# A change to a kernel

A Trainium2 kernel in raw Bass for eight cores. Each change is traced through the code before it is run; then its result is given, and at the end why.

## The inputs

From the reference program:

~~~python
kernel_name = 'mk_seq_postln_d1_jaxref_1024_22cbdc'
def setup_inputs(seed: int = 0):
    np.random.seed(seed)
    _w = jnp.asarray
    def _L0_attn_setup():
        import jax, jax.numpy as jnp
        import numpy as np
        DIM = 1024
        NUM_HEADS = 16
        NUM_GROUPS = 8
        def grouped_linear(x, w, b):
            B, N, Cin = x.shape
            G = w.shape[0]
            xg = x.reshape(B, N, G, Cin // G)
            out = jnp.einsum('bngi,gio->bngo', xg, w)
            out = out.reshape(B, N, -1)
            if b is not None:
                out = out + b
            return out
        key = jax.random.key(seed)
        k1, k2, k3, k4 = jax.random.split(key, 4)
        G = NUM_GROUPS
        x = jax.random.normal(k1, (2, 2048, DIM), dtype=jnp.float32)
        w_qkv = jax.random.normal(k2, (G, DIM // G, 3 * DIM // G), dtype=jnp.float32) * (DIM // G) ** (-0.5)
        w_proj = jax.random.normal(k3, (G, DIM // G, DIM // G), dtype=jnp.float32) * (DIM // G) ** (-0.5)
        b_proj = jax.random.normal(k4, (DIM,), dtype=jnp.float32) * 0.02
        return {'x': x, 'w_qkv': w_qkv, 'w_proj': w_proj, 'b_proj': b_proj}
    _L0_attn_in = _L0_attn_setup()
    def _L0_ffn_setup():
        import jax, jax.numpy as jnp
        import numpy as np
        HIDDEN = 1024
        INNER = 4096
        def _weight_quant(w):
            scale = 1.0 / jnp.clip(jnp.mean(jnp.abs(w)), 1e-05)
            wq = jnp.clip(jnp.round(w * scale), -1.0, 1.0) / scale
            return w + jax.lax.stop_gradient(wq - w)
        def _act_quant(x):
            scale = 127.0 / jnp.clip(jnp.max(jnp.abs(x), axis=-1, keepdims=True), 1e-05)
            xq = jnp.clip(jnp.round(x * scale), -128.0, 127.0) / scale
            return x + jax.lax.stop_gradient(xq - x)
        def _bitlinear(x, w):
            return jnp.einsum('bsi,oi->bso', _act_quant(x), _weight_quant(w))
        key = jax.random.key(seed)
        k0, k1, k2, k3 = jax.random.split(key, 4)
        x = jax.random.normal(k0, (4, 2048, HIDDEN), dtype=jnp.float32)
        w_gate = jax.random.normal(k1, (INNER, HIDDEN), dtype=jnp.float32) / np.sqrt(HIDDEN)
        w_up = jax.random.normal(k2, (INNER, HIDDEN), dtype=jnp.float32) / np.sqrt(HIDDEN)
        w_down = jax.random.normal(k3, (HIDDEN, INNER), dtype=jnp.float32) / np.sqrt(INNER)
        return {'x': x, 'w_gate': w_gate, 'w_up': w_up, 'w_down': w_down}
    _L0_ffn_in = _L0_ffn_setup()
    _d = {
        "L0_attn_x": _L0_attn_in["x"],
        "L0_attn_w_qkv": _L0_attn_in["w_qkv"],
        "L0_attn_w_proj": _L0_attn_in["w_proj"],
        "L0_attn_b_proj": _L0_attn_in["b_proj"],
        "L0_ffn_w_gate": _L0_ffn_in["w_gate"],
        "L0_ffn_w_up": _L0_ffn_in["w_up"],
        "L0_ffn_w_down": _L0_ffn_in["w_down"],
    }
    _x0 = _d["L0_attn_x"]
    _d["L0_attn_x"] = jax.random.normal(jax.random.fold_in(jax.random.key(seed), 1), (8, 2048, 1024), dtype=_x0.dtype)
    del _x0
    return _d
~~~

## The kernel

This version passes the check below. Parts that the changes do not touch are left out, as marked.

~~~python
import contextlib
from collections import deque
import numpy as np
import concourse.bass as bass
import concourse.mybir as mybir
from concourse.bass_utils import run_bass_kernel_spmd
F32 = mybir.dt.float32
BF16 = mybir.dt.bfloat16
# ... lines 9 to 14 stand in the diff
C0 = 16.0
EPS = 1e-5
RND = 1536.0
BASE = 16512
LIMIT = 229344
class Sem:
    def __init__(self, ctx, nc, name):
# ... lines 22 to 24 left out
    def tok(self):
        return (self, self.n)
class Queue:
    def __init__(self, sem, attach):
        self.sem = sem
# ... lines 30 to 34 left out
        for tok in after:
# ... lines 36 to 44 left out
    def do(self, fn, *after, tick=True):
        need = self._needed(after)
        last = None
        if need and self.attach:
            last = need.pop()
        for s, v in need:
            self.ops.append((None, s.handle, v, None))
        if tick:
            self.sem.n += 1
        self.ops.append((fn, last, self.sem.handle if tick else None, 1))
        return (self.sem, self.sem.n) if tick else None
    def dma(self, sem, out, in_, *after, accum=None, transpose=False):
        for s, v in self._needed(after):
            self.ops.append((None, s.handle, v, None))
        sem.n += 16
        if transpose:
            fn = lambda e: e.dma_start_transpose(out, in_)
        elif accum is not None:
            fn = lambda e: e.dma_start(out, in_, accum_op=accum)
        else:
            fn = lambda e: e.dma_start(out, in_)
        self.ops.append((fn, None, sem.handle, 16))
        return (sem, sem.n)
# ... lines 68 to 70 left out
    def replay(self, e):
        for fn, a, b, n in self.ops:
# ... lines 73 to 76 left out
            if a is not None:
                ins.wait_op(a[0].handle, a[1], "sem-ge")
            if b is not None:
                ins.then_inc(b, n)
def build():
    nc = bass.Bass("TRN2", target_bir_lowering=False)
    ctx = contextlib.ExitStack()
    xT_d = nc.dram_tensor("xT", [8, 128, 2048], F32, kind="ExternalInput")
    x_d = nc.dram_tensor("x", [2048, 1024], F32, kind="ExternalInput")
    wqkv_d = nc.dram_tensor("wqkv", [128, 3072], F32, kind="ExternalInput")
    wproj_d = nc.dram_tensor("wproj", [128, 1024], F32, kind="ExternalInput")
    bproj_d = nc.dram_tensor("bproj", [1, 1024], F32, kind="ExternalInput")
    w_d = [nc.dram_tensor(n, [32, 128, 1024], F32, kind="ExternalInput")
           for n in ("wg", "wu", "wd")]
    y_d = nc.dram_tensor("y", [2048, 1024], F32, kind="ExternalOutput")
    k_s = nc.dram_tensor("k_s", [8, 128, 2048], BF16, kind="Internal")
    v_s = nc.dram_tensor("v_s", [8, 128, 3072], BF16, kind="Internal")
    q_s = nc.dram_tensor("q_s", [8, 128, 1024], BF16, kind="Internal")
    rd_s = nc.dram_tensor("rd_s", [32, 1024], F32, kind="Internal")
    at_s = nc.dram_tensor("at_s", [16, 128, 8, 128], BF16, kind="Internal")
    xp_s = nc.dram_tensor("xp_s", [2048, 1024], F32, kind="Internal")
    off = [BASE]
    def alloc(name, shape, dtype, at=None):
        nbytes = mybir.dt.size(dtype)
        for d in shape[1:]:
            nbytes *= d
        nbytes = (nbytes + 31) // 32 * 32
        if at is None:
            at = off[0]
# ... lines 106 to 115 stand in the diff
    Q_sb = [alloc(f"Q{i}", [128, 1024], BF16)[0] for i in range(2)]
    P_sb = [alloc(f"P{i}", [128, 1024], BF16)[0] for i in range(3)]
# ... lines 118 to 127 stand in the diff
        xqT.append(t_)
        if i == 0:
            QS, _ = alloc("QS", [128, 2, 1024], BF16, at=o_)
    T_sb = [alloc(f"T{i}", [128, 512], F32)[0] for i in range(2)]
    h_sb, hh_sb, h_o = [], [], []
    for i in range(2):
        t_, o_ = alloc(f"h{i}", [128, 4096], BF16)
        h_sb.append(t_)
        hh_sb.append(alloc(f"hh{i}", [128, 4096], FP16, at=o_)[0])
        h_o.append(o_)
    wqkv_sb, _ = alloc("wqkv_sb", [128, 3072], BF16, at=h_o[0])
    hqT, hqT_o = [], []
    for i in range(2):
        t_, o_ = alloc(f"hqT{i}", [128, 32, 128], BF16)
        hqT.append(t_)
        hqT_o.append(o_)
    Y2, Y2_o = [], []
    for i in range(2):
        t_, o_ = alloc(f"Y2{i}", [128, 1024], F32)
# ... lines 147 to 152 stand in the diff
    asum, _ = alloc("asum", [128, 96], F32)
    wst, _ = alloc("wst", [128, 24], F32)
    lnA, _ = alloc("lnA", [128, 32], F32)
    lnB, _ = alloc("lnB", [128, 32], F32)
    tsc, _ = alloc("tsc", [128, 16], F32)
    csc, _ = alloc("csc", [128, 16], F32)
    sdc, _ = alloc("sdc", [128, 16], F32)
# ... lines 160 to 165 stand in the diff
    def bank(i, n=1, lo=0):
        return ps[:, 512 * i + lo: 512 * (i + n)]
    sems = {}
    def sem(name):
        if name not in sems:
            sems[name] = Sem(ctx, nc, name)
        return sems[name]
    pe = Queue(sem("pe"), False)
    act = Queue(sem("act"), True)
    dve = Queue(sem("dve"), True)
    pool = Queue(sem("pool"), True)
    sp = Queue(sem("sp"), False)
    free = {i: [] for i in range(8)}
    t_ones = pool.do(lambda e: e.memset(ones[:, :], 1.0))
# ... lines 180 to 274 stand in the diff
        while budget[0] > 0 and not wdone[0]:
            nxt = next(wgen, None)
# ... lines 277 to 285 stand in the diff
    qs_free = [None, None]
    def qkv_unit(p, what, j):
        c = {"q": p, "k": 8 + p, "v": 16 + p}[what]
        g, co = c // 3, (c % 3) * 128
        b = 6 + unit[0] % 2
# ... lines 291 to 297 stand in the diff
                    ps[:, 512 * b + 128 * i:512 * b + 128 * (i + 1)],
                    xT_sb[:, g, 512 * j + 128 * i:512 * j + 128 * (i + 1)], wt,
                    start=True, stop=True), *pre, tick=(i == 3))
            dst = V_sb[buf][:, 4 * j:4 * j + 4, :].rearrange(
                "p k (a c) -> p k a c", a=3)[:, :, 0:3:2, :]
            src = bank(b).rearrange("p (k a c) -> p k a c", k=4, a=2)
            t = dve.do(lambda e: e.tensor_copy(dst, src), tp, last_pv.get(p - 2), vst.get(p - 2))
            vt[(p, j)] = t
            if j == 3:
                vst[p] = pool.dma(sem(f"vst{p}"), v_s[p],
                                  V_sb[buf][:, :, :].rearrange("p k c -> p (k c)"), t, t_v1[buf])
        else:
            tp = pe.do(lambda e: e.matmul(bank(b), wt, xT_sb[:, g, 512 * j:512 * j + 512],
                                          start=True, stop=True), *pre)
            if what == "k":
                t = dve.do(lambda e: e.tensor_copy(K_sb[buf][:, 512 * j:512 * j + 512], bank(b)),
                           tp, last_st.get(p - 2), kst.get(p - 2))
                kt[(p, j)] = t
                if j == 3:
                    kst[p] = pool.dma(sem(f"kst{p}"), k_s[p], K_sb[buf][:, :], t)
            elif j < 2:
                t = dve.do(lambda e: e.tensor_copy(Q_sb[buf][:, 512 * j:512 * j + 512], bank(b)),
                           tp, last_st.get(p - 2))
                qt[(p, j)] = t
            else:
                t = dve.do(lambda e: e.tensor_copy(QS[:, buf, 512 * (j - 2):512 * (j - 1)], bank(b)),
                           tp, qs_free[buf])
                if j == 3:
                    qst[p] = pool.dma(sem(f"qst{p}"), q_s[p], QS[:, buf, :], t)
                    qs_free[buf] = qst[p]
        free[b] = [t]
        t_qkv_last[0] = tp
    def qkv_units(p):
        for j in range(4):
            yield p, "k", j
            if j < 2:
                yield p, "q", j
            yield p, "v", j
        yield p, "q", 2
        yield p, "q", 3
    def load_pair(P):
        buf, p = P % 2, P % 8
        t = pool.dma(sem(f"kl{buf}"), K_sb[buf][:, :], k_s[p], kst[p], kst.get(P - 2), last_st[P - 2])
        tq = pool.dma(sem(f"ql{buf}"), Q_sb[buf][:, :], q_s[p], qst[p], last_st[P - 2])
        tv = pool.dma(sem(f"vl{buf}"), V_sb[buf][:, :, :].rearrange("p k c -> p (k c)"), v_s[p],
                      vst[p], vst.get(P - 2), last_pv[P - 2])
        for j in range(4):
            kt[(P, j)] = t
            vt[(P, j)] = tv
        qt[(P, 0)] = qt[(P, 1)] = tq
# ... lines 348 to 360 stand in the diff
        return P, qc, kc
    def emit_st(i):
        P, qc, kc = step_of(i)
        buf = P % 2
        sb = 2 * (i % 2)
        pre = (exp_tok.get(i - 2), kt[(P, kc // 4)], qt[(P, qc)])
        for h in range(2):
            lo = 64 * h
            t = pe.do(lambda e, lo=lo, h=h: e.matmul(
                bank(sb + h), K_sb[buf][lo:lo + 64, 128 * kc:128 * kc + 128],
                Q_sb[buf][lo:lo + 64, 512 * qc:512 * qc + 512],
                start=True, stop=True, tile_position=(lo, 0)), *pre, tick=(h == 1))
        st_tok[i] = t
        last_st[P] = t
        exp_tok[i] = act.do(lambda e: e.activation(
            P_sb[i % 3][:, :], bank(sb, 2), AF.Exp, bias=-C0, scale=0.125),
            pv_tok.get(i - 3), t)
        free[sb] = free[sb + 1] = [exp_tok[i]]
    def emit_pv(i):
        P, qc, kc = step_of(i)
        buf = P % 2
        for h in range(2):
            pre = [exp_tok[i], vt[(P, kc // 4)], t_v1[buf]]
            if kc == 0:
                pre.append(pv_free[h])
            t = pe.do(lambda e, h=h: e.matmul(
                bank(4 + h), V_sb[buf][:, kc, 64 * h:64 * h + 128], P_sb[i % 3][:, 512 * h:512 * h + 512],
# ... lines 388 to 395 stand in the diff
        last_pv[P] = t
        if kc == 15:
            norm(2 * P + qc, td)
    def norm(u, td):
# ... lines 400 to 406 stand in the diff
        t1 = pool.dma(s, R8[b][64:128, 0:8], U[0:1, 512:1024].rearrange("r (q c) -> r q c", c=8))
        def recip():
            t2 = dve.do(lambda e: e.reciprocal(R8[b][:, 8:16], R8[b][:, 0:8]), t1, r8_tok[b])
            t3 = pool.dma(sem(f"rds{b}"), rd_s[u].rearrange("(q c) -> q c", c=8), R8[b][:, 8:16], t2)
            r8_tok[b] = t3
            sr = sem(f"rb{b}")
            pool.dma(sr, RB[b][0:64, :], rd_s[u:u + 1, 0:512].broadcast_to([64, 512]), t3, rb_free[b])
# ... lines 414 to 424 stand in the diff
                ao_free[b] = t5
                at_tok[(p, qg)] = t5
            later.append((now[0] + 3, mult))
        later.append((now[0] + 3, recip))
    def run_later(force=False):
        again = True
        while again:
            again = False
            for n, (when, fn) in enumerate(later):
                if force or when <= now[0]:
                    later.pop(n)
                    fn()
# ... lines 437 to 459 stand in the diff
        while bg and left > 0:
            cost, fn = bg.popleft()
            left -= cost
            fn()
        bg_credit[0] = min(0.0, left)
    bg_credit = [0.0]
    xb_free = [[], []]
# ... lines 467 to 473 left out
    def load_tile(t):
        b = t % 2
        s = sem(f"xb{b}")
        t1 = pool.dma(s, XB[b][:, :], x_d[128 * t:128 * t + 128, :], *xb_free[b])
        xb_tok[t] = pool.dma(s, XB[b][:, :], bproj_d[0:1, :].broadcast_to([128, 1024]), t1,
                             accum=ALU.add)
    def load_at(t):
        b = t % 2
        atl_tok[t] = pool.dma(sem(f"atl{b}"), AT[b][:, :, :], at_s[t], at_free[b],
                              *[at_tok[(p, t // 4)] for p in range(8)])
# ... lines 484 to 490 left out
        for _ in range(3):
# ... lines 492 to 495 left out
    def ln_stats(ln, src, tok):
        box = {}
# ... lines 498 to 504 left out
    def proj_half(t, hf):
        b = t % 2
        bk = 6 + hf
        for j in range(4):
            g = 4 * hf + j
            tp = pe.do(lambda e, g=g, j=j: e.matmul(
# ... lines 511 to 514 left out
        td = dve.do(lambda e: e.tensor_tensor(XB[b][:, sl], bank(bk), XB[b][:, sl], ALU.add),
                    tp, xb_tok[t])
        free[bk] = [td]
        if hf == 0:
            ytok[0] = td
            return
        at_free[b] = tp
        y = XB[b]
        s0, s1, box = ln_stats(lnA, y, (ytok[0], td))
        bg.append((0.62, s0))
        bg.append((2.6, s1))
        def x0():
            box["x"] = dve.do(lambda e: e.tensor_scalar(y[:, :], y[:, :], lnA[:, 12:13], lnA[:, 14:15],
                                                        ALU.subtract, ALU.mult), box["t"])
            xp_tok[t] = sp.dma(sem(f"xps{b}"), xp_s[128 * t:128 * t + 128, :], y[:, :], box["x"])
        def x1():
            o = dve.do
            tt = o(lambda e: e.tensor_reduce(lnA[:, 16:17], y[:, :], AX.X, ALU.max,
# ... lines 533 to 541 stand in the diff
            tt = dve.do(lambda e: e.tensor_scalar(XQh[:, :], y[:, :], lnA[:, 19:20], RND,
                                                  ALU.mult, ALU.add), box["s"], xq_free[0])
            xb_free[b] = [tt, xp_tok[t]]
            tt = dve.do(lambda e: e.tensor_scalar(XQ[:, :], XQh[:, :], -RND, None, ALU.add), tt)
            xqT_tok[t] = sp.dma(sem(f"xqT{b}"), xqT[b][:, :, :], XQ[:, :], tt, xqT_free[b],
                                qs_free[0], qs_free[1], transpose=True)
            xq_free[0] = xqT_tok[t]
        bg.append((0.8, x0))
        bg.append((2.2, x1))
        bg.append((1.2, x2))
# ... lines 552 to 558 left out
    def gu_block(t, oc):
        b = t % 2
        gb, ub = pairs[pair_i[0] % len(pairs)]
# ... lines 562 to 564 left out
        T = T_sb[k]
# ... lines 566 to 568 left out
        for w, bk in ((0, gb), (1, ub)):
            for half in range(2):
                for ic in range(4 * half, 4 * half + 4):
                    pre = [xqT_tok[t], t_tern[(w, 8 * q + ic)]]
                    if ic == 0:
                        pre += free[bk]
                    tp = pe.do(lambda e, ic=ic, w=w, bk=bk: e.matmul(
# ... lines 576 to 579 left out
            if w == 0:
                ta = act.do(lambda e: e.activation(T[:, :], bank(gb), AF.Tanh, bias=0.0,
                                                   scale=tsc[:, t:t + 1]), tp, T_free[k], sc_tok[t])
# ... lines 583 to 585 left out
            else:
# ... lines 587 to 591 left out
                bg.append((0.7, lambda: hmax(t, oc, th)))
            yield
        if oc == 7:
            xqT_free[b] = tp
            bg.append((1.0, lambda: hscale(t)))
            for c in range(4):
                bg.append((0.75, lambda c=c: hquant(t, c)))
    h_alias = [[], []]
    hm_tok = {}
    def hmax(t, oc, th):
        hm_tok[t] = dve.do(lambda e: e.tensor_reduce(hm[:, 8 * (t % 2) + oc:8 * (t % 2) + oc + 1],
                                                     h_sb[t % 2][:, 512 * oc:512 * oc + 512],
                                                     AX.X, ALU.max, apply_absolute_value=True), th)
    hs_tok = {}
    def hscale(t):
# ... lines 607 to 616 stand in the diff
        sl = slice(1024 * c, 1024 * c + 1024)
        tt = dve.do(lambda e: e.tensor_scalar(hh_sb[b][:, sl], h_sb[b][:, sl], hm[:, 19:20], RND,
                                              ALU.mult, ALU.add), hs_tok[t])
        tt = dve.do(lambda e: e.tensor_scalar(h_sb[b][:, sl], hh_sb[b][:, sl], -RND, None, ALU.add), tt)
        alias = hqT_alias[b] if t < 2 else []
        tk = sp.dma(sem(f"hqT{b}{c}"), hqT[b][:, 8 * c:8 * c + 8, :], h_sb[b][:, sl], tt,
                    hqT_free[b], *alias, transpose=True)
        hq_tok[(t, c)] = tk
        h_free[b] = tk
        if c == 3:
            h_alias[b] = [hq_tok[(t, j)] for j in range(4)]
    hqT_alias = [[], []]
    y2_tok = {}
    y2_free = [[], []]
    y_tok = []
    def load_xp(t):
        b = t % 2
        y2_tok[t] = sp.dma(sem(f"y2l{b}"), Y2[b][:, :], xp_s[128 * t:128 * t + 128, :],
                           xp_tok[t], *y2_free[b])
    def down(t):
        b = t % 2
        pr = pairs[pair_i[0] % len(pairs)]
# ... lines 639 to 644 stand in the diff
            for jc in range(32):
                pre = [hq_tok[(t, jc // 8)], t_tern[(2, jc)]]
                if jc == 0:
                    pre += free[bk]
                tp = pe.do(lambda e, jc=jc, bk=bk, sl=sl: e.matmul(
                    bank(bk), hqT[b][:, jc, :], W_sb[2][:, jc, sl],
                    start=(jc == 0), stop=(jc == 31)), *pre, tick=(jc == 31))
                if jc % 4 == 3:
# ... lines 653 to 659 stand in the diff
        hqT_free[b] = tp
        s0, s1, box = ln_stats(lnB, Y, tds)
        def fin():
            tt = dve.do(lambda e: e.tensor_scalar(Y[:, :], Y[:, :], lnB[:, 12:13], lnB[:, 14:15],
                                                  ALU.subtract, ALU.mult), box["t"])
            tk = sp.dma(sem(f"yst{b}"), y_d[128 * t:128 * t + 128, :], Y[:, :], tt)
            y2_free[b] = [tk]
            y_tok.append(tk)
# ... lines 668 to 710 stand in the diff
        bgstep(1.0)
    seq = [("P", 1), ("GU", 0), ("P", 2), ("GU", 1), ("X", 0), ("D", 0)]
    for t in range(2, 7):
        seq += [("P", t + 1), ("GU", t), ("X", t - 1), ("D", t - 1)]
    seq += [("GU", 7), ("X", 6), ("D", 6), ("P", 8), ("X", 7), ("D", 7), ("P", 9), ("GU", 8)]
    for t in range(9, 15):
        seq += [("P", t + 1), ("GU", t), ("X", t - 1), ("D", t - 1)]
    seq += [("GU", 15), ("X", 14), ("D", 14), ("X", 15), ("D", 15)]
    n_q = 7 * 2 + 8 * 32 + 6 * 16
    rate = (NSTEP - ast[0]) / (n_q - 4.0)
# ... lines 721 to 745 stand in the diff
                    bgstep(1.0)
                pairs = [(6, 7), (0, 1), (2, 3), (4, 5)]
                load_at(8)
            proj_half(t, 0)
            tick(0.3)
            proj_half(t, 1)
            tick(0.3)
            if t + 1 < 16:
                load_tile(t + 1)
                if t + 1 != 8:
                    load_at(t + 1)
# ... lines 757 to 772 stand in the diff
                y2_free[t] = [stage_tok[t]]
            load_xp(t)
        else:
            while (t, 3) not in hq_tok:
                bgstep(1.0)
            for _ in down(t):
                tick(1.1)
    while bg:
        bgstep(1.0)
    sp.wait(*y_tok)
    with nc.Block() as block:
        @block.sync
        def _(e):
            sp.replay(e)
        @block.scalar
        def _(e):
            act.replay(e)
        @block.vector
        def _(e):
            dve.replay(e)
        @block.tensor
        def _(e):
            pe.replay(e)
        @block.gpsimd
        def _(e):
# ... lines 798 to 800 left out
def kernel(L0_attn_x, L0_attn_w_qkv, L0_attn_w_proj, L0_attn_b_proj,
# ... lines 802 to 805 left out
    xT = [np.ascontiguousarray(x[c].T).reshape(8, 128, 2048) for c in range(8)]
    wqkv = np.ascontiguousarray(f32(L0_attn_w_qkv).transpose(1, 0, 2)).reshape(128, 3072)
# ... lines 808 to 821 left out
~~~

## The check

Each version is built for the chip and then run in the instruction-level simulator with its race detector on. The run must end, and the outputs must be finite and agree with the reference within bounds. A version can fail by a data race, a semaphore race, a deadlock, NaN or inf, wrong values, a read of memory that it has not written, or a refusal by the build. The simulator fills memory that was never written with NaN and refuses most reads of bytes that still belong to an earlier tile. The race detector takes semaphore waits and drains, with what follows from them, as order. Queue order serves between TensorE's matmuls and transposes, except in the row-tile case below; on another engine it does not order a compute instruction's write after an earlier compute instruction's read, whatever the distance. It also counts as data races, when nothing orders them, two engines on one PSUM bank and 32-partition quadrant, reads included; two matmuls from different row tiles of one tiling mode into one bank and quadrant; and two Pool instructions in which different Q7 cores both read or both write the same 16 partitions, the cores being counted from each operand's start partition. A wait on an engine's compute instruction covers its earlier compute instructions. Most reads of SBUF or PSUM bytes last written under another tensor's name are refused, padding included.

## Change 1, to the kernel above

~~~diff
--- before.py
+++ after.py
@@ -9,6 +9,7 @@
 FP16 = mybir.dt.float16
 FP8 = mybir.dt.float8e4
 I32 = mybir.dt.int32
+I8 = mybir.dt.int8
 AF = mybir.ActivationFunctionType
 ALU = mybir.AluOpType
 AX = mybir.AxisListType
@@ -106,10 +107,11 @@
             off[0] = at + nbytes
         assert at + nbytes <= LIMIT, f"SBUF overflow: {name} {at + nbytes}"
         return nc.alloc_sbuf_tensor_at(name, list(shape), dtype, offset=at), at
-    W_sb = []
+    W_sb, W_o = [], []
     for n in ("wgq", "wuq", "wdq"):
         t_, wo = alloc(n, [128, 32, 1024], FP8)
         W_sb.append(t_)
+        W_o.append(wo)
     xT_sb, _ = alloc("xT_sb", [128, 8, 2048], BF16, at=wo)
     K_sb = [alloc(f"K{i}", [128, 2048], BF16)[0] for i in range(2)]
     V_sb = [alloc(f"V{i}", [128, 16, 192], BF16)[0] for i in range(2)]
@@ -118,10 +120,14 @@
     AO = [alloc(f"AO{i}", [128, 512], BF16)[0] for i in range(2)]
     AT = [alloc(f"AT{i}", [128, 8, 128], BF16)[0] for i in range(2)]
     wproj_sb, _ = alloc("wproj_sb", [128, 1024], BF16)
-    XB = [alloc(f"XB{i}", [128, 1024], F32)[0] for i in range(2)]
+    XB, XB_o = [], []
+    for i in range(2):
+        t_, o_ = alloc(f"XB{i}", [128, 1024], F32)
+        XB.append(t_)
+        XB_o.append(o_)
     XQ, XQo = alloc("XQ", [128, 1024], BF16)
     XQh, _ = alloc("XQh", [128, 1024], FP16, at=XQo)
-    G1, _ = alloc("G1", [128, 1024], BF16)
+    G1 = [alloc(f"G1{i}", [128, 1024], I8)[0] for i in range(2)]
     xqT = []
     for i in range(2):
         t_, o_ = alloc(f"xqT{i}", [128, 8, 128], BF16)
@@ -147,6 +153,7 @@
         Y2.append(t_)
         Y2_o.append(o_)
     U_sb = [alloc(f"U{i}", [128, 1024], F32)[0] for i in range(2)]
+    U_sb += [alloc(f"U{2 + i}", [128, 1024], F32, at=XB_o[i])[0] for i in range(2)]
     RB = [alloc(f"RB{i}", [128, 512], F32)[0] for i in range(2)]
     R8 = [alloc(f"R8{i}", [128, 16], F32)[0] for i in range(2)]
     ones, _ = alloc("ones", [128, 128], F32)
@@ -160,6 +167,7 @@
     hm, _ = alloc("hm", [128, 32], F32)
     stage_o = [Y2_o[0], Y2_o[1], hqT_o[1], hqT_o[1] + 4096,
                h_o[1], h_o[1] + 4096, hqT_o[0], hqT_o[0] + 4096]
+    stage_o += [W_o[1] + 4096 * i for i in range(8)]
     stage = [alloc(f"stage{i}", [128, 1024], F32, at=o)[0]
              for i, o in enumerate(stage_o)]
     ps = ctx.enter_context(nc.psum_tensor("ps", [128, 4096], F32))
@@ -180,95 +188,137 @@
     t_v1 = []
     for i in range(2):
         t_v1.append(pool.do(lambda e, i=i: e.memset(V_sb[i][:, :, 64:128], 1.0)))
-    t_wqkv = pool.dma(sem("wqkv"), wqkv_sb[:, :], wqkv_d[:, :])
-    t_xT = {}
-    for g in (0, 2, 5, 3, 6, 1, 4, 7):
-        t_xT[g] = pool.dma(sem(f"xT{g}"), xT_sb[:, g, :], xT_d[g])
+    stage_tok = [None] * 16
+    t_w, t_xT = {}, {}
+    def wcols(g, n=1):
+        return slice(384 * g, 384 * (g + n))
+    for n, (g, s_, lo) in enumerate(((2, 6, 0), (0, 6, 384), (5, 7, 0))):
+        t_w[g] = sp.dma(sem(f"w0{n}"), stage[s_][:, lo:lo + 384], wqkv_d[:, wcols(g)])
+    first = ((2, 0), (0, 0), (5, 0), (2, 1), (0, 1), (5, 1))
+    for n, (g, hf) in enumerate(first):
+        t_xT[(g, hf)] = sp.dma(sem(f"x0{n}"), stage[n][:, :], xT_d[g][:, 1024 * hf:1024 * hf + 1024])
+    for g, s_, lo in ((2, 6, 0), (0, 6, 384), (5, 7, 0)):
+        t_w[g] = act.do(lambda e, g=g, s_=s_, lo=lo: e.copy(
+            wqkv_sb[:, wcols(g)], stage[s_][:, lo:lo + 384]), t_w[g])
+        stage_tok[s_] = t_w[g]
+    t_first = t_xT[(5, 1)]
+    for n, (g, hf) in enumerate(first):
+        dst = xT_sb[:, g, 1024 * hf:1024 * hf + 1024]
+        if n in (0, 3, 4):
+            t_xT[(g, hf)] = act.do(lambda e, n=n, dst=dst: e.copy(dst, stage[n][:, :]), t_xT[(g, hf)])
+        else:
+            t_xT[(g, hf)] = dve.do(lambda e, n=n, dst=dst: e.tensor_copy(dst, stage[n][:, :]),
+                                   t_xT[(g, hf)])
+        stage_tok[n] = t_xT[(g, hf)]
+    for g, n in ((3, 2), (6, 2), (1, 1)):
+        t = pool.dma(sem(f"w1{g}"), wqkv_sb[:, wcols(g, n)], wqkv_d[:, wcols(g, n)], t_first)
+        for k in range(n):
+            t_w[g + k] = t
+    for g in (3, 6, 1, 4, 7):
+        t_xT[(g, 0)] = t_xT[(g, 1)] = pool.dma(sem(f"xT{g}"), xT_sb[:, g, :], xT_d[g])
     t_wproj = pool.dma(sem("wproj"), wproj_sb[:, :], wproj_d[:, :])
-    order = []
-    for w in (0, 1):
-        order += [("sum", w, k) for k in range(32)]
-    for q in range(4):
+    order = [("sum", 1, k, k % 8, True) for k in range(32)]
+    order += [("red", 1)]
+    order += [("sum", 0, k, k % 8, True) for k in range(16, 32)]
+    order += [("sum", 0, k, k, True) for k in range(16)]
+    order += [("red", 0), ("fin", 1), ("fin", 0)]
+    order += [("tern", 0, k, k, False) for k in range(16)]
+    order += [("tern", 1, k, k % 8, True) for k in range(16)]
+    for q in (2, 3):
         for w in (0, 1):
-            order += [("tern", w, 8 * q + j) for j in range(8)]
-    order += [("sum", 2, k) for k in range(32)]
-    order += [("tern", 2, k) for k in range(32)]
-    NFULL = 128
-    slot_of = [n % 8 if n < NFULL else (n - NFULL) % 4 for n in range(len(order))]
-    stage_tok = [None] * 8
+            order += [("tern", w, 8 * q + j, j, True) for j in range(8)]
+    order += [("sum", 2, k, k % 4, True) for k in range(32)]
+    order += [("red", 2), ("fin", 2)]
+    order += [("tern", 2, k, k % 4, True) for k in range(32)]
+    loads = [o for o in order if len(o) == 5 and o[4]]
     load_tok = {}
-    loads_out = [0]
-    t_tern = {}
-    t_stat = {}
-    g1_tok = [None]
+    n_load = [0]
+    t_tern, t_stat = {}, {}
+    t_red = {}
+    g1_tok = [None, None]
+    g1_n = [0]
     unit = [0]
     t_qkv_last = [None]
-    def load_more(upto):
-        while loads_out[0] < min(upto, len(order)):
-            n = loads_out[0]
-            kind, w, k = order[n]
-            s = slot_of[n]
-            load_tok[n] = sp.dma(sem(f"stg{s}"), stage[s][:, :], w_d[w][k],
-                                 stage_tok[s])
-            loads_out[0] += 1
-    def stats(w):
-        t = dve.do(lambda e: e.tensor_reduce(wst[:, 8 * w:8 * w + 1], asum[:, 32 * w:32 * w + 32],
-                                             AX.X, ALU.add), dve.sem.tok())
-        b = 6 + unit[0] % 2
-        unit[0] += 1
-        tp = pe.do(lambda e: e.matmul(ps[:, 512 * b:512 * b + 1], ones[:, :], wst[:, 8 * w:8 * w + 1],
-                                      start=True, stop=True), t, t_ones, *free[b])
-        t = dve.do(lambda e: e.tensor_scalar(wst[:, 8 * w + 1:8 * w + 2], ps[:, 512 * b:512 * b + 1],
-                                             1.0 / 4194304.0, 1e-5, ALU.mult, ALU.max), tp)
-        free[b] = [t]
-        dve.do(lambda e: e.tensor_scalar(wst[:, 8 * w + 2:8 * w + 3], wst[:, 8 * w + 1:8 * w + 2],
-                                         0.5, None, ALU.mult), t)
-        t = dve.do(lambda e: e.tensor_scalar(wst[:, 8 * w + 3:8 * w + 4], wst[:, 8 * w + 1:8 * w + 2],
-                                             -0.5, None, ALU.mult), t)
+    slot_user = [None] * 16
+    done_users = set()
+    def load_more():
+        while n_load[0] < len(loads):
+            o = loads[n_load[0]]
+            kind, w, k, s_, _ = o
+            if slot_user[s_] is not None and slot_user[s_] not in done_users:
+                return
+            load_tok[o] = sp.dma(sem(f"stg{s_}"), stage[s_][:, :], w_d[w][k], stage_tok[s_])
+            slot_user[s_] = ("tern", 0, k, s_, False) if kind == "sum" and w == 0 and k < 16 else o
+            n_load[0] += 1
+    def used(o, t):
+        stage_tok[o[3]] = t
+        done_users.add(o)
+        load_more()
+    def reduce_w(w):
+        t_red[w] = dve.do(lambda e: e.tensor_reduce(
+            wst[:, 8 * w:8 * w + 1], asum[:, 32 * w:32 * w + 32], AX.X, ALU.add), dve.sem.tok())
+        box = {}
+        def total():
+            b = 6 + unit[0] % 2
+            unit[0] += 1
+            t_red[w] = pe.do(lambda e: e.matmul(
+                ps[:, 512 * b:512 * b + 1], ones[:, :], wst[:, 8 * w:8 * w + 1],
+                start=True, stop=True), t_red[w], t_ones, *free[b])
+            t = dve.do(lambda e: e.tensor_scalar(wst[:, 8 * w + 1:8 * w + 2], ps[:, 512 * b:512 * b + 1],
+                                                 1.0 / 4194304.0, 1e-5, ALU.mult, ALU.max), t_red[w])
+            free[b] = [t]
+            t_stat[w] = dve.do(lambda e: e.reciprocal(wst[:, 8 * w + 2:8 * w + 3],
+                                                      wst[:, 8 * w + 1:8 * w + 2]), t)
+        later.append((now[0] + 4, total))
+    def final_w(w):
+        if w not in t_stat:
+            return False
+        t = t_stat[w]
         if w == 0:
-            t = dve.do(lambda e: e.tensor_scalar(wst[:, 4:5], wst[:, 1:2], 0.5 / 127.0, None, ALU.mult), t)
-        if w == 1:
-            t = dve.do(lambda e: e.tensor_scalar(wst[:, 12:13], wst[:, 9:10], wst[:, 1:2],
-                                                 0.5 / 16129.0, ALU.mult, ALU.mult), t)
+            dve.do(lambda e: e.tensor_scalar(wst[:, 4:5], wst[:, 1:2], 0.5 / 127.0, None, ALU.mult), t)
+            t_stat["c"] = dve.do(lambda e: e.tensor_scalar(
+                wst[:, 12:13], wst[:, 9:10], wst[:, 1:2], 0.5 / 16129.0, ALU.mult, ALU.mult), t_stat[1])
         if w == 2:
-            t = dve.do(lambda e: e.tensor_scalar(wst[:, 20:21], wst[:, 17:18], 1.0 / 127.0, None, ALU.mult), t)
-        t_stat[w] = t
+            t_stat["d"] = dve.do(lambda e: e.tensor_scalar(
+                wst[:, 20:21], wst[:, 17:18], 1.0 / 127.0, None, ALU.mult), t)
+        return True
     def weight_ops():
-        for n, (kind, w, k) in enumerate(order):
-            s = slot_of[n]
-            def a(n=n, w=w, k=k, s=s, kind=kind):
-                if kind == "sum":
-                    stage_tok[s] = dve.do(
-                        lambda e: e.tensor_reduce(asum[:, 32 * w + k:32 * w + k + 1], stage[s][:, :],
-                                                  AX.X, ALU.add, apply_absolute_value=True),
-                        load_tok[n])
-                    load_more(n + 9 if n + 9 <= NFULL else max(NFULL, n + 5))
+        for o in order:
+            if o[0] == "red":
+                reduce_w(o[1])
+                yield 0.2, None
+                continue
+            if o[0] == "fin":
+                while not final_w(o[1]):
+                    yield None, None
+                yield 0.4, None
+                continue
+            kind, w, k, s_, loaded = o
+            src = stage[s_]
+            if kind == "sum":
+                t = dve.do(lambda e, w=w, k=k, src=src: e.tensor_reduce(
+                    asum[:, 32 * w + k:32 * w + k + 1], src[:, :], AX.X, ALU.add,
+                    apply_absolute_value=True), load_tok[o])
+                if not (w == 0 and k < 16):
+                    used(o, t)
                 else:
-                    if w not in t_stat:
-                        stats(w)
-                    g1_tok[0] = dve.do(
-                        lambda e: e.tensor_scalar(G1[:, :], stage[s][:, :], wst[:, 8 * w + 3:8 * w + 4],
-                                                  None, ALU.is_lt),
-                        g1_tok[0], t_stat[w], load_tok[n])
-            def b(n=n, w=w, k=k, s=s):
-                if w == 2:
-                    dst = W_sb[2][:, k, :]
-                else:
-                    dst = W_sb[w][:, k, :]
-                extra = t_qkv_last[0] if w == 2 else None
-                t = dve.do(
-                    lambda e: e.scalar_tensor_tensor(dst, stage[s][:, :], wst[:, 8 * w + 2:8 * w + 3],
-                                                     G1[:, :], ALU.is_gt, ALU.subtract, saturate=False),
-                    g1_tok[0], extra)
-                g1_tok[0] = t
-                stage_tok[s] = t
-                t_tern[(w, k)] = t
-                load_more(n + 9 if n + 9 <= NFULL else max(NFULL, n + 5))
-            if kind == "sum":
-                yield 1.25, a
-            else:
-                yield 0.78, a
-                yield 1.15, b
+                    stage_tok[s_] = t
+                yield 1.25, None
+                continue
+            b = g1_n[0] % 2
+            g1_n[0] += 1
+            t = dve.do(lambda e, w=w, src=src, b=b: e.tensor_scalar(
+                G1[b][:, :], src[:, :], wst[:, 8 * w + 2:8 * w + 3], 1.0, ALU.mult, ALU.min),
+                g1_tok[b], t_stat[w], load_tok.get(o))
+            used(o, t)
+            yield 0.8, None
+            extra = t_qkv_last[0] if w == 2 else None
+            g1_tok[b] = dve.do(lambda e, w=w, k=k, b=b: e.tensor_scalar(
+                W_sb[w][:, k, :], G1[b][:, :], -1.0, None, ALU.max, saturate=False), t, extra)
+            t_tern[(w, k)] = g1_tok[b]
+            yield 0.75, None
+    later = []
+    now = [0]
     wgen = weight_ops()
     wdone = [False]
     def weight_step(budget):
@@ -277,9 +327,10 @@
             if nxt is None:
                 wdone[0] = True
                 return
+            if nxt[0] is None:
+                return
             budget[0] -= nxt[0]
-            nxt[1]()
-    load_more(8)
+    load_more()
     kt, vt, qt = {}, {}, {}
     last_st, last_pv = {}, {}
     kst, vst, qst = {}, {}, {}
@@ -291,7 +342,7 @@
         unit[0] += 1
         buf = p % 2
         wt = wqkv_sb[:, g * 384 + co:g * 384 + co + 128]
-        pre = [t_wqkv, t_xT[g], *free[b]]
+        pre = [t_w[g], t_xT[(g, j // 2)], *free[b]]
         if what == "v":
             for i in range(4):
                 tp = pe.do(lambda e, i=i: e.matmul(
@@ -348,13 +399,11 @@
     NSTEP = 512
     exp_tok, st_tok, pv_tok = {}, {}, {}
     at_tok = {}
-    u_free = [[], []]
+    u_free = [[], [], [], []]
     ao_free = [None, None]
     r8_tok = [None, None]
     rb_free = [None, None]
     pv_free = [None, None]
-    later = []
-    now = [0]
     def step_of(i):
         P, r = divmod(i, 32)
         qc, kc = divmod(r, 16)
@@ -388,8 +437,9 @@
                 start=(kc == 0), stop=(kc == 15)), *pre, tick=(h == 1 or kc == 15))
             if kc == 15:
                 u = 2 * P + qc
-                td = dve.do(lambda e, h=h: e.tensor_copy(U_sb[u % 2][:, 512 * h:512 * h + 512], bank(4 + h)),
-                            t, *u_free[u % 2])
+                ub = u % 4 if u < 14 else u % 2
+                td = dve.do(lambda e, h=h: e.tensor_copy(U_sb[ub][:, 512 * h:512 * h + 512], bank(4 + h)),
+                            t, *u_free[ub])
                 pv_free[h] = td
                 free[4 + h] = [td]
         pv_tok[i] = t
@@ -400,7 +450,8 @@
         P, qc = divmod(u, 2)
         b = u % 2
         p, qg = P % 8, 2 * (P // 8) + qc
-        U = U_sb[b]
+        ub = u % 4 if u < 14 else u % 2
+        U = U_sb[ub]
         s = sem(f"den{b}")
         pool.dma(s, R8[b][0:64, 0:8], U[64:65, 0:512].rearrange("r (q c) -> r q c", c=8),
                  td, r8_tok[b])
@@ -414,11 +465,12 @@
             t4 = pool.dma(sr, RB[b][64:128, :], rd_s[u:u + 1, 512:1024].broadcast_to([64, 512]))
             def mult():
                 ta = pool.do(lambda e: e.tensor_tensor(
-                    AO[b][0:64, :], U[0:64, 0:512], RB[b][0:64, :], ALU.mult), ao_free[b], t4)
+                    AO[b][0:64, :], U[0:64, 0:512], RB[b][0:64, :], ALU.mult), ao_free[b],
+                    pool.sem.tok(), t4)
                 tb = pool.do(lambda e: e.tensor_tensor(
                     AO[b][64:128, :], U[64:128, 512:1024], RB[b][64:128, :], ALU.mult))
                 rb_free[b] = tb
-                u_free[b] = [tb, t1]
+                u_free[ub] = [tb, t1]
                 t5 = pool.dma(sem(f"at{P}_{qc}"),
                               at_s[4 * qg:4 * qg + 4, :, p, :].rearrange("t r q -> r t q"),
                               AO[b][:, :].rearrange("r (t q) -> r t q", t=4), tb, ta)
@@ -437,23 +489,25 @@
                     again = True
                     break
     ast = [0]
-    def att_step():
+    def att_steps(n):
         i = ast[0]
         if i >= NSTEP:
-            return False
-        now[0] += 1
-        P, qc, kc = step_of(i)
+            return
+        n = min(n, NSTEP - i)
         if i == 0:
             emit_st(0)
             emit_st(1)
-        if i + 2 < NSTEP:
-            emit_st(i + 2)
-        emit_pv(i)
-        ast[0] += 1
-        run_later()
-        if qc == 0 and kc == 4 and 8 <= P + 1 < 16:
-            load_pair(P + 1)
-        return True
+        for k in range(n):
+            if i + 2 + k < NSTEP:
+                emit_st(i + 2 + k)
+        for k in range(n):
+            now[0] += 1
+            emit_pv(i + k)
+            ast[0] += 1
+            run_later()
+            P, qc, kc = step_of(i + k)
+            if qc == 0 and kc == 4 and 8 <= P + 1 < 16:
+                load_pair(P + 1)
     bg = deque()
     def bgstep(us):
         left = us + bg_credit[0]
@@ -533,9 +587,9 @@
                                              apply_absolute_value=True), box["x"])
             tt = o(lambda e: e.tensor_scalar(lnA[:, 17:18], lnA[:, 16:17], 1e-5, None, ALU.max), tt)
             o(lambda e: e.tensor_scalar(tsc[:, t:t + 1], lnA[:, 17:18], wst[:, 4:5], None, ALU.mult),
-              tt, t_stat[0])
+              tt, t_stat["c"])
             sc_tok[t] = o(lambda e: e.tensor_scalar(csc[:, t:t + 1], lnA[:, 17:18], lnA[:, 17:18],
-                                                    wst[:, 12:13], ALU.mult, ALU.mult), t_stat[1])
+                                                    wst[:, 12:13], ALU.mult, ALU.mult), t_stat["c"])
             tt = o(lambda e: e.reciprocal(lnA[:, 18:19], lnA[:, 17:18]), tt)
             box["s"] = o(lambda e: e.tensor_scalar(lnA[:, 19:20], lnA[:, 18:19], 127.0, None, ALU.mult), tt)
         def x2():
@@ -607,10 +661,8 @@
         o = dve.do
         c = 8 * (t % 2)
         tt = o(lambda e: e.tensor_reduce(hm[:, 16:17], hm[:, c:c + 8], AX.X, ALU.max), hm_tok[t])
-        tt = o(lambda e: e.tensor_scalar(hm[:, 17:18], hm[:, 16:17], 1e-5, None, ALU.max), tt)
-        o(lambda e: e.tensor_scalar(sdc[:, t:t + 1], hm[:, 17:18], wst[:, 20:21], None, ALU.mult),
-          tt, t_stat[2])
-        tt = o(lambda e: e.reciprocal(hm[:, 18:19], hm[:, 17:18]), tt)
+        tt = o(lambda e: e.tensor_scalar(sdc[:, t:t + 1], hm[:, 16:17], 1e-5, None, ALU.max), tt)
+        tt = o(lambda e: e.reciprocal(hm[:, 18:19], sdc[:, t:t + 1]), tt)
         hs_tok[t] = o(lambda e: e.tensor_scalar(hm[:, 19:20], hm[:, 18:19], 127.0, None, ALU.mult), tt)
     def hquant(t, c):
         b = t % 2
@@ -639,6 +691,8 @@
         pair_i[0] += 1
         tds = []
         Y = Y2[b]
+        t_sd = dve.do(lambda e: e.tensor_scalar(sdc[:, t:t + 1], sdc[:, t:t + 1], wst[:, 20:21], None,
+                                                ALU.mult), hs_tok[t], t_stat["d"])
         for hf in range(2):
             bk = pr[hf]
             sl = slice(512 * hf, 512 * hf + 512)
@@ -653,7 +707,7 @@
                     if jc == 31:
                         td = dve.do(lambda e, bk=bk, sl=sl: e.scalar_tensor_tensor(
                             Y[:, sl], bank(bk), sdc[:, t:t + 1], Y[:, sl], ALU.mult, ALU.add),
-                            hs_tok[t], y2_tok[t], tp)
+                            t_sd, y2_tok[t], tp)
                         free[bk] = [td]
                         tds.append(td)
                     yield
@@ -668,43 +722,39 @@
         bg.append((0.62, s0))
         bg.append((2.6, s1))
         bg.append((0.8, fin))
-    b0 = [12.0]
-    weight_step(b0)
-    units = deque(qkv_units(0))
-    for n in range(14):
-        if units:
-            qkv_unit(*units.popleft())
-        b0[0] = 0.6
-        weight_step(b0)
-    credit = [0.0]
-    units = deque()
+    for u_ in (("k", 0), ("q", 0), ("v", 0), ("k", 1), ("v", 1)):
+        qkv_unit(0, *u_)
+    credit = [2.6]
+    units = deque([(0, "k", 2), (0, "v", 2), (0, "k", 3), (0, "v", 3), (0, "q", 1),
+                   (0, "q", 2), (0, "q", 3)])
     for i in range(256):
         P = i // 32
-        if i % 32 == 0 and P + 1 < 8:
-            units = deque(qkv_units(P + 1))
-        att_step()
-        if units and i % 2 == 1:
+        if i % 32 == 8 and P + 1 < 8:
+            units.extend(qkv_units(P + 1))
+        att_steps(1)
+        if units and (i < 8 or i % 2 == 1):
             qkv_unit(*units.popleft())
-        credit[0] += 0.75
+        credit[0] = min(credit[0] + 0.62, 3.0)
         if credit[0] > 0:
             weight_step(credit)
-        if i == 250:
-            load_tile(0)
+    assert not units
     def att(n):
         for _ in range(n):
-            att_step()
-            credit[0] += 0.9
-            if credit[0] > 0 and not wdone[0]:
+            att_steps(1)
+            credit[0] = min(credit[0] + 0.8, 3.0)
+            if credit[0] > 0:
                 weight_step(credit)
+    xb_free[0], xb_free[1] = list(u_free[2]), list(u_free[3])
+    load_tile(0)
+    load_tile(1)
+    att(16)
+    load_at(0)
+    load_at(1)
     att(10)
-    load_at(0)
-    load_tile(1)
-    load_at(1)
-    att(4)
     proj_half(0, 0)
     att(1)
     proj_half(0, 1)
-    for _ in range(10):
+    for _ in range(9):
         att(1)
         bgstep(1.0)
     while bg:
@@ -721,25 +771,28 @@
     acc = [0.0]
     def tick(bgus):
         acc[0] += rate
-        while acc[0] >= 1.0 and ast[0] < NSTEP:
-            acc[0] -= 1.0
-            att_step()
+        if acc[0] >= 2.0 and ast[0] < NSTEP:
+            acc[0] -= 2.0
+            att_steps(2)
         if ast[0] >= NSTEP:
             now[0] += 1
             run_later()
         if not wdone[0]:
-            credit[0] = min(credit[0], 0.0) + 0.75
+            credit[0] = min(credit[0] + 0.9, 2.0)
             if credit[0] > 0:
                 weight_step(credit)
         bgstep(bgus)
-    while (1, 31) not in t_tern:
-        credit[0] = 1.0
-        weight_step(credit)
+    def need_weights(w, k):
+        while (w, k) not in t_tern:
+            credit[0] = 1.0
+            weight_step(credit)
+            if credit[0] == 1.0:
+                run_later(force=True)
     for kind, t in seq:
         if kind == "P":
             if t == 8:
                 while ast[0] < NSTEP:
-                    att_step()
+                    att_steps(1)
                 while later:
                     run_later(force=True)
                 while bg:
@@ -757,16 +810,15 @@
         elif kind == "GU":
             if t == 0:
                 h_alias[0] = [t_qkv_last[0]]
-                hqT_alias[0] = [stage_tok[6], stage_tok[7]]
-            if t == 1:
-                h_alias[1] = [stage_tok[4], stage_tok[5]]
             for oc in range(8):
+                need_weights(1, 8 * (oc // 2) + 7)
+                if t == 0 and oc == 7:
+                    hqT_alias[0] = [stage_tok[6], stage_tok[7]]
+                    h_alias[1] = [stage_tok[4], stage_tok[5]]
                 for _ in gu_block(t, oc):
                     tick(0.62)
         elif kind == "X":
-            while not wdone[0]:
-                credit[0] = 1.0
-                weight_step(credit)
+            need_weights(2, 31)
             if t == 0:
                 hqT_alias[1] = [stage_tok[2], stage_tok[3]]
             if t < 2:
~~~

### Trace

1. Hunks in order.
   - Adds `I8`.
   - Keeps the `W_sb` offsets in `W_o` and the XB offsets in `XB_o`. `G1` becomes two int8 tiles.
   - `U_sb[2]`, `U_sb[3]` are laid over XB0/XB1.
   - `stage[8..15]` are laid over `W_sb[1]`.
   - x and wqkv start-up goes through the stages, with ACT/DVE copies.
   - New weight order, `load_more`, `reduce_w`/`total`, `final_w`, and a two-op ternary.
   - `pre` uses `t_w` and `t_xT[(g, j // 2)]`.
   - U slots become `u % 4 if u < 14 else u % 2`.
   - `mult` gains `pool.sem.tok()`.
   - `att_step` becomes `att_steps(n)`.
   - `t_stat["c"]` and `t_stat["d"]` are new, and sdc is scaled in `down`.
   - The main schedule changes, `tick` issues pairs of steps, and `need_weights` is new.

2. Space. G1 goes from 2048 bytes to 2 × 1024. The new U and stage tensors take `at=`. The sum does not grow.

3. Start-up. Stage 6 receives columns 0:384 and 384:768, stage 7 receives 0:384, and stages 0..5 receive the x halves. Each copy waits for its DMA token. `stage_tok[6]` ends as the later ACT copy, which covers the earlier one. `t_w` gets 2, 0, 5, then 3, 4, 6, 7, 1, so all eight groups exist. Pair 0 uses g = 0, 2, 5, and its halves come from `first`. The first `load_more` waits on `stage_tok[s_]`. Closed.

4. Does the weight ring deadlock or overwrite?
   - The sum of w=0, k=0..15 sits in slots 0..15, with user `("tern", 0, k, s_, False)`, the same tuple that `used` adds later.
   - The load for tern 1, k=0 (slot 0) is refused until tern 0, k=0 is done, then issued behind its token.
   - Middle trip: tern 1, k=8 needs slot 0 released by tern 1, k=0.
   - Last trip: w=2, k=31 uses slot 3, released by k=27.
   - No cycle appears.

5. Stages 8..15 against `W_sb[1]`. Tern 1, k=0 writes bytes 0..1023 of `W_sb[1]`, which lie in stage 8. Tern 0, k=8 read stage 8 earlier on DVE. The write waits on `t`, a later DVE instruction, and a wait covers the earlier ones. All 32 rows are rewritten under the `W_sb` name before PE reads them, by `need_weights` and `t_tern`. Closed.

6. Ternary arithmetic. w/s is clipped above at 1, stored as int8, then clipped below at -1. With w about N(0,1)/32 and s about 0.025, w/s stays near -7..1, inside int8. The result needs round-to-nearest on the int8 write; the Trainium skill does not say how that conversion rounds. Left as a small doubt.

7. Stats. The second instruction of `final_w(0)` reads `wst[:, 1:2]` with no wait of its own for that column. The earlier DVE reciprocal in `total` waited on the token of that write, so the queue has already passed it. For sdc, `t_sd` waits for `hs_tok[t]`, later than the reciprocal that reads sdc. Closed.

8. Can `total` for w=2 land in an open accumulation in bank 6 or 7?
   - Units before it are 96 + 2 = 98, so b = 6.
   - Credit after 256 + 36 steps is 3.0 + 158.1 + 28.8 = 189.9. The reduction comes when the credit passes 220.4, at tick 34, the last of GU 0.
   - The rate is 220/362 = 0.608. Ten pairs have been issued by then, so `now + 4` falls in pair 12, at tick 40.
   - By the 32 ticks per GU in `n_q`, that is the end of the first block of GU 1, where bank 6 is closed.
   - The exact yield lines are left out, so this rests on that count.

9. U over XB. u = 2, 3, 6, 7, 10, 11 use the aliased slots. The last `mult` runs near step 198, and `load_tile` comes after 256 behind `u_free[2]` and `u_free[3]`. These hold the Pool multiply and the den DMA. u=14 reuses slot 0 behind u=12's tokens. Closed.

10. qkv pacing. The seven remaining units of pair 0 go out at i=0..6; k2 is out before st(8) at i=6. Later pairs put 12 units on odd i 9..31, and st(32) comes at i=30, after k0 and q0. Closed.

11. `att_steps(2)`. Is every slot of `P_sb` released before its next write? `P_sb` still has `range(3)`, and `emit_st(i)` issues the exp into `P_sb[i % 3]` with waits `pv_tok.get(i - 3), t`.
    - With n=1 at step i, `emit_st(i + 2)` asks for `pv_tok[i - 1]`, which exists.
    - With n=2 the first loop runs `emit_st(i + 2)` and `emit_st(i + 3)` before any `emit_pv`. The second asks for `pv_tok.get(i)`, and `emit_pv(i)` comes only in the second loop. The key is missing, so the result is None and no wait is made.

12. Real numbers. ast is 292 at the start of `seq`, and acc first reaches 2 at tick 4 (4 × 0.608 = 2.43).
    - `att_steps(2)` issues st(294), then st(295). Exp(295) writes `P_sb[295 % 3]` = `P_sb[1]`.
    - Its waits are `pv_tok.get(292)` = None and the PE token of st(295).
    - `emit_pv(292)` then issues matmuls reading `P_sb[292 % 3]` = `P_sb[1]`, waiting on `exp_tok[292]`.
    - On PE, pv(292) stands after st(295), so the token that exp(295) waits for does not cover it.

13. Does another path order them? Exp(295) follows exp(294) on ACT, which waits for pv(291) and st(294). None of these is after pv(292). Pv(292) waits for exp(292), V and possibly `pv_free`, none of which is after exp(295). An ACT write and a PE read of one tile are therefore unordered in both directions, and pv(292) may also read step 295's values. The Trainium skill's big-picture page states that engines run in parallel and meet only through semaphores.

14. The S banks in the same pair: st(295) uses banks 2 and 3 and waits for `exp_tok[293]`, already issued. That side is ordered; only P lacks its release.

15. Forecast. The missing P release occurs in every paired call and does not depend on timing. Wrong values would follow from the same overlap, but the race detector should meet the unordered accesses first. The int8 rounding and the hidden yield placement are lesser doubts. The expected failure is a data race on `P_sb`, between the exp of step i+3 and the PV matmuls of step i.

Verdict before the run: it fails with a data race (chance of passing: 4 in 100).

### Result

The version failed with a data race.

~~~text
RaceCondition: Single-core race (core 0)
WRITE(P1_54) without proper synchronization with prior op READ(P1_54) which is PE instruction #1395, but this WRITE is only synchronized with PE instructions through #1394.
Prior Instruction I-5439 :  PE Matmult out=[dt.float32@ps_set+2048:[[4096, 128], [1, 512]]] in=[dt.bfloat16@P1_54_set:[[1024, 128], [1, 512]], dt.bfloat16@V1_50_set+768:[[3072, 128], [1, 128]]] start_tensor_calc=False stop_tensor_calc=False tile_size=(128, 128) tile_position=(0, 0) 
Current Instruction I-1074 : ACT Activation wait:S[pe]>=709 out=[dt.bfloat16@P1_54_set:[[1024, 128], [1, 1024]]] in=[dt.float32@ps_set+1024:[[4096, 128], [1, 1024]], -16, 0.125, 0] func=ActivationFunctionType.Exp  update:S[act]++1
~~~

## Trying a fix

Steps 11 to 13 found it. The message's WRITE of `P1_54` is the Exp, waiting for `S[pe]>=709`, ordered through PE #1394; READ #1395 is the PV matmul queued behind. A repair can issue `exp(i + 3)` after `pv_tok[i]` exists; a fourth P tile alone exceeds the 192 bytes left.

~~~diff
--- before.py
+++ after.py
@@ -422,7 +422,9 @@
         st_tok[i] = t
         last_st[P] = t
+    def emit_exp(i):
+        sb = 2 * (i % 2)
         exp_tok[i] = act.do(lambda e: e.activation(
             P_sb[i % 3][:, :], bank(sb, 2), AF.Exp, bias=-C0, scale=0.125),
-            pv_tok.get(i - 3), t)
+            pv_tok.get(i - 3), st_tok[i])
         free[sb] = free[sb + 1] = [exp_tok[i]]
     def emit_pv(i):
@@ -496,6 +498,7 @@
         n = min(n, NSTEP - i)
         if i == 0:
-            emit_st(0)
-            emit_st(1)
+            for k in range(2):
+                emit_st(k)
+                emit_exp(k)
         for k in range(n):
             if i + 2 + k < NSTEP:
@@ -503,4 +506,6 @@
         for k in range(n):
             now[0] += 1
+            if i + 2 + k < NSTEP:
+                emit_exp(i + 2 + k)
             emit_pv(i + k)
             ast[0] += 1
~~~

PE keeps its order of two S steps and then two PV steps. Exp of step i+3 now waits for the token of PV i, which never depends on that exp, so no wait cycle appears. Single steps keep their order, and space is unchanged. What remains is what the race hid: the int8 rounding and the placement of the third weight total in bank 6, which the tick count puts outside an open group. Chance of passing: 84 in 100.

The patched version passed the check.

The run confirms that issuing the Exp of step i+3 after `emit_pv(i)` closes the race, and shows no second fault; the patched version was not run on a chip. It cures the fault and keeps the S steps and PV steps in pairs on the PE queue. It gives up the Exp of step i+3 running before PV of step i, which three P tiles do not allow. The placement of `total` in bank 6 still rests on the tick count.

## Why change 1 failed

The deciding rule is the code's own: a release looked up with `pv_tok.get` is a wait only if its key is stored when the instruction is emitted. Before the change, `att_step` emitted st(i+2) and then pv(i), so the key was i-1, stored for every i from 1 on; at i=0 the tile had no earlier reader. A chip would be exposed too: by the Trainium skill's big-picture page, the engines run in parallel and synchronize only through semaphores, so ACT may overwrite the P tile before PE reads it (not run).

The trace in hindsight. The forecast was right, and by the real cause. Steps 11 and 12 decided it: the missing key, then the exp of step 295 against the PV of step 292.

Step 15 is false in "occurs in every paired call". By the tick count in `n_q`, whose yields stand partly in left-out lines, 110 paired calls run from 292 to 512, before the single steps at `("P", 8)`. In the last, i=510, both i+2 and i+3 reach `NSTEP` and no st is emitted, so 109 calls have the gap. Step 11's "which exists" is false at i=0 alone, where `pv_tok[-1]` is missing and no release is needed.

Step 8 rested on yields in left-out lines, and step 6 left the int8 rounding as a doubt. The patched version changes neither the weight code nor the order of the ticks, and it passed with both in place. So neither failed the check, though the yield lines remain unseen and the chip's rounding stays open.

To carry over. When a loop that looks up release tokens with `dict.get` is regrouped to issue several producers before their consumers, recompute the deepest look-ahead and check that each release key is already stored wherever the buffer had an earlier user, since a missing key silently drops the wait.
